# A change to a kernel

A Trainium2 kernel in raw Bass. Each change is traced through the code before it is run; then its result is given, and at the end why.

## The inputs

From the reference program:

~~~python
kernel_name = 'mk_perceiver_d1_seqx_r2_0c1513'
~~~

The reference program's inputs, by name, type and shape:

~~~text
x: float32 [16, 64, 512]
ctx_1024: float32 [16, 512, 512]
L0_xattn_Wq: float32 [512, 512]
L0_xattn_bq: float32 [512]
L0_xattn_Wk: float32 [512, 512]
L0_xattn_bk: float32 [512]
L0_xattn_Wv: float32 [512, 512]
L0_xattn_bv: float32 [512]
L0_xattn_Wo: float32 [512, 512]
L0_xattn_bo: float32 [512]
L0_attn_Wqkvg: float32 [2048, 512]
L0_attn_bqkvg: float32 [2048]
L0_attn_wave_frequency: float32 [16]
L0_attn_wave_damping: float32 [16]
L0_attn_wave_phase: float32 [16]
L0_attn_field_coupling: float32 [16, 16]
L0_attn_Wout: float32 [512, 512]
L0_attn_bout: float32 [512]
L0_ffn_W1: float32 [2048, 512]
L0_ffn_b1: float32 [2048]
L0_ffn_W2: float32 [512, 2048]
L0_ffn_b2: float32 [512]
~~~

## The kernel

This version passes the check below. Parts that the changes do not touch are left out, as marked.

~~~python
from contextlib import ExitStack
from concourse import bass, mybir
F32 = mybir.dt.float32
F32R = mybir.dt.float32r
I8 = mybir.dt.int8
ALU = mybir.AluOpType
ACT = mybir.ActivationFunctionType
AX = mybir.AxisListType
P = 128
B, T, D = 16, 64, 512
S = 512
SC = S // P
# ... lines 13 to 17 left out
NT = B * T // P
DC = D // P
FC = FF // P
# ... lines 21 to 32 left out
def perceiver_kernel(nc, x, ctx, wq, wk, wv, woT, bo, wgT, bg, freq, damp, phase, coup, woutT, bout, w1T, w2T, b2,
                     small, out):
    st = ExitStack()
    with st:
        def sb(name, shape, dt=F32):
            return st.enter_context(nc.sbuf_tensor(name, shape, dt))
        def sem(name):
# ... lines 40 to 69 left out
        lag_lo = sb("lag_lo", [P, T], F32R)
        lag_none = sb("lag_none", [P, T])
# ... lines 72 to 74 left out
        ident = sb("ident", [P, P])
        ones = sb("ones", [P, 1])
        mask8 = sb("mask8", [P, E8])
        xn = sb("xn", [P, 2, D])
# ... lines 79 to 89 left out
        ctok = sb("ctok", [P, NT])
# ... lines 91 to 98 left out
        (ctxr,), (wgraw,), (wk_lo,), (qfT, conv), (wst,) = region(
            [("ctxr", [P, 4, SC, D], F32)],
            [("wgraw", [P, 4, DC, D], F32)],
            [("wk_lo", [P, DC, D], F32R)],
            [("qfT", [P, DC, B * T], F32), ("conv", [P, NT, D], F32)],
            [("wst", [P, 4, FF], F32)])
        (ctx2,), \
            (xn6, targ, tdec, habs, cpr, wpar, wtmp, cpl, tpos), \
            (wv_hi, wv_lo, wgq_lo), (toe_hi, toe_lo, _, woutraw), (wave_hi, wave_lo) = region(
            [("ctx2", [P, 4, SC, D], F32)],
# ... lines 109 to 111 left out
            [("wv_hi", [P, DC, D], F32R), ("wv_lo", [P, DC, D], F32R), ("wgq_lo", [P, DC, D], F32R)],
            [("toe_hi", [P, H, P], F32R), ("toe_lo", [P, H, P], F32R), ("apart", [P, DC, D], F32),
             ("woutraw", [P, DC, D], F32)],
            [("wave_hi", [P, DC, B * T], F32R), ("wave_lo", [P, DC, B * T], F32R)])
        (m1_hi, m1_lo), (mt, wk_hi), (wgq_hi,), (wout_hi, wout_lo) = region(
            [("m1_hi", [P, DC, D], F32R), ("m1_lo", [P, DC, D], F32R)],
            [("mt", [P, 4, S], F32), ("wk_hi", [P, DC, D], F32R)],
            [("wgq_hi", [P, DC, D], F32R)],
            [("wout_hi", [P, DC, D], F32R), ("wout_lo", [P, DC, D], F32R)])
        (wkraw, wqraw), (qT,), (wgg_hi, wgg_lo) = region(
            [("wkraw", [P, DC, D], F32), ("wqraw", [P, DC, D], F32)],
            [("qT", [P, DC, B * T], F32)],
            [("wgg_hi", [P, DC, D], F32R), ("wgg_lo", [P, DC, D], F32R)])
        ((wvo_hi, wvo_lo, s_t, work, prob, at, amsb, amt_hi, amt_lo),
# ... lines 126 to 128 left out
         (wab, turns, sum_k, sum_q, bias_x)) = region(
            [("wvo_hi", [P, DC, D], F32R), ("wvo_lo", [P, DC, D], F32R),
             ("s_t", [P, S], F32), ("work", [P, S], F32), ("prob", [P, S], F32), ("at", [P, 2, SC, T], F32),
# ... lines 132 to 140 left out
        bank = [st.enter_context(nc.psum_tensor(f"bank{n}", [P, 512], F32)) for n in range(8)]
        small_in, bo_in, wo_in, wv_in = map(sem, ("small_in", "bo_in", "wo_in", "wv_in"))
        wst_in = [sem(f"wst_in{n}") for n in range(3)]
        wab_in = [sem(f"wab_in{n}") for n in range(3)]
        wqk_in = [sem(f"wqk_in{n}") for n in range(DC)]
        x_in = [sem(f"x_in{n}") for n in range(4)]
        ctx_in = [sem(f"ctx_in{n}") for n in range(8)]
        kvb_in, wout_in, bout_in, b2_in, stored = map(sem, ("kvb_in", "wout_in", "bout_in", "b2_in", "stored"))
        wg_in = [sem(f"wg_in{n}") for n in range(4)]
        pool_step, dve_step = sem("pool_step"), sem("dve_step")
        consts, par_in, tpos_ok = sem("consts"), sem("par_in"), sem("tpos_ok")
        ln_stats, ln_var, ln_rstd, ln_ready, xn_turned, xt_hi_ok, xt_lo_ok = map(sem, (
            "ln_stats", "ln_var", "ln_rstd", "ln_ready", "xn_turned", "xt_hi_ok", "xt_lo_ok"))
        m1_ps, m1_hi_ok, m1_lo_ok, wvo_ps, wvo_hi_ok, wvo_lo_ok = map(sem, (
            "m1_ps", "m1_hi_ok", "m1_lo_ok", "wvo_ps", "wvo_hi_ok", "wvo_lo_ok"))
        sums_ok, sumq_ok, qbias_ps, qbias_ok, u_ps, ctok_sum, ctok_ok, xbias_ps, xbias_ok, xres_ok = map(sem, (
            "sums_ok", "sumq_ok", "qbias_ps", "qbias_ok", "u_ps", "ctok_sum", "ctok_ok", "xbias_ps", "xbias_ok",
            "xres_ok"))
        abs_ok, abssum_ps, scale_ok, scaled_ok, tern_ok = map(sem, (
            "abs_ok", "abssum_ps", "scale_ok", "scaled_ok", "tern_ok"))
        q_ps, q_ok = sem("q_ps"), sem("q_ok")
# ... lines 162 to 168 stand in the diff
            "prob_turned", "at_ok", "am_ps", "am_ok", "amt_ps", "amt_hi_ok", "amt_lo_ok",
            "att_ps", "x1_ok"))
        wg_hi_ok, wg_lo_ok = ([sem(f"wg_{part}_ok{n}") for n in range(4)] for part in ("hi", "lo"))
        k_ps, v_ps, kb_ok, kact_ok, kfeat_ok, vb_ok, dep_ok, dep_hi_ok, dep_lo_ok = map(sem, (
            "k_ps", "v_ps", "kb_ok", "kact_ok", "kfeat_ok", "vb_ok", "dep_ok", "dep_hi_ok", "dep_lo_ok"))
        wq_ps, qact_ok, qf_ok, wg_ps, gate_ok, qg_ok = map(sem, (
            "wq_ps", "qact_ok", "qf_ok", "wg_ps", "gate_ok", "qg_ok"))
        conv_odd_ok = sem("conv_odd_ok")
        toe_zero, toe_in, lag_ok, conv_ps, conv_ok, conv_turned, cvt_hi_ok, cvt_lo_ok, mixed, wave_ok, \
            wave_hi_ok, wave_lo_ok = map(sem, (
                "toe_zero", "toe_in", "lag_ok", "conv_ps", "conv_ok", "conv_turned", "cvt_hi_ok", "cvt_lo_ok",
                "mixed", "wave_ok", "wave_hi_ok", "wave_lo_ok"))
        wout_hi_ok, wout_lo_ok, bout_ok, out_ps, x2_ok, b2_ok = map(sem, (
            "wout_hi_ok", "wout_lo_ok", "bout_ok", "out_ps", "x2_ok", "b2_ok"))
        w1s_ok, w2s_ok, up_ps, gelu_ok, g_hi_ok, g_lo_ok, down_used, last_down, final_ok = map(sem, (
# ... lines 184 to 190 left out
        def token(t):
            return slice(t * P, t * P + P)
# ... lines 193 to 200 left out
        def ctx_tile(b):
            return (ctxr if b % 8 < 4 else ctx2)[:, b % 4, :, :]
        def w_chunk(k):
            q = k % 4
            return rows(w1T)[:, q, :] if k < 4 else rows(w2T)[:, 4 * q:4 * q + 4, :]
        def w_place(k, at):
            return at if k < 4 else at.rearrange("p (c n) -> p c n", c=4)
# ... lines 208 to 216 stand in the diff
            return 4 + t if t < 4 else t - 2
        def first_xn(t):
# ... lines 219 to 225 stand in the diff
        @block.sync
        def _(sp):
            def first_loads(o):
                sp.dma_start(wqraw[:, o, :], rows(wq)[:, o, :]).then_inc(wqk_in[o], 16)
# ... lines 230 to 248 left out
            for b in range(B):
                if b == 4:
                    sp.wait_ge(ctok_ok, 1)
                    sp.wait_ge(mix_ok, 1)
                    sp.wait_ge(norm_ok, 1)
                if b >= 8:
                    sp.wait_ge(am_ps, b // 2 - 3)
                sp.dma_start(ctx_tile(b), rows(ctx[b])).then_inc(ctx_in[b % 8], 16)
# ... lines 257 to 264 left out
                if b == 4:
                    sp.wait_ge(lag_ok, 2)
                    sp.wait_ge(tpos_ok, 5)
                    for m, part in enumerate((lag_hi, lag_lo)):
                        sp.dma_start(lags[m, :, T:2 * T], lag_none[0:H, :]).then_inc(lag_put, 16)
                        sp.dma_start(lags[m, :, 0:T], f(part[0:H, :])).then_inc(lag_put, 16)
            for n in range(4):
                sp.wait_ge(am_ps, 5 + n // 2)
# ... lines 273 to 285 left out
            for m, part in enumerate((toe_hi, toe_lo)):
                shifted = bass.AP(tensor=lags.tensor, offset=m * H * 2 * T, ap=[[1, T], [2 * T, H], [1, T]])
                for q in range(2):
                    sp.dma_start(f(part[q * T:q * T + T, :, (1 - q) * T:(1 - q) * T + T]),
# ... lines 290 to 298 left out
        def _(pool):
            steps = [0]
            def link(ins):
                steps[0] += 1
                ins.then_inc(pool_step, 1)
                pool.wait_ge(pool_step, steps[0])
            link(pool.memset(ident[:, :], 0.0))
            pool.affine_select(out=ident[:, :], in_=ident[:, :], compare_op=ALU.not_equal, fill=1.0, base=0,
# ... lines 307 to 315 left out
            pool.iota(tpos[:, NC:CT], pattern=[[1, 1]], base=T - 1, channel_multiplier=-1,
# ... lines 317 to 331 left out
                                   ALU.mult).then_inc(ln_rstd, 1)
            for t in range(NT):
                rstd(t)
            def attn_bias(t):
# ... lines 336 to 341 stand in the diff
                rstd(NT + t)
            pool.wait_ge(k_ps, NT)
            pool.wait_ge(v_ps, NT)
            for m, buf in enumerate((toe_hi, toe_lo)):
                for q in range(2):
                    if m or q:
                        pool.wait_ge(toe_zero, 2 * m + q)
                    pool.memset(f(buf[q * T:q * T + T, :, q * T:q * T + T]), 0.0).then_inc(toe_zero, 1)
# ... lines 350 to 379 left out
        def _(act):
            def ln_apply(n, t, to):
                act.wait_ge(ln_rstd, 2 * n + 2)
                act.activation(to, resid[:, t, :], ACT.Identity, bias=ln_nb[:, n:n + 1],
                               scale=ln_rs[:, n:n + 1]).then_inc(ln_ready, 1)
            def xt_part(n, t, src):
                act.wait_ge(xn_turned, n + 1)
                act.activation(xt_hi[:, :, token(t)], src[:, :].rearrange("p (c n) -> p c n", c=DC),
                               ACT.Copy).then_inc(xt_hi_ok, 1)
# ... lines 389 to 391 left out
            act.activation(cpl[0:H, :], cpl[0:H, :], ACT.Exp, bias=nmax[0:H, :], scale=1.0,
                           accum_out=rsum[0:H, :]).then_inc(cexp_ok, 1)
            def m1_hi_part(e):
                act.wait_ge(m1_ps, e + 1)
                act.activation(m1_hi[:, e, :], bank[e][:, :], ACT.Copy).then_inc(m1_hi_ok, 1)
            def wvo_hi_part(d):
                act.wait_ge(wvo_ps, d + 1)
                act.activation(wvo_hi[:, d, :], wvo_bank(d)[:, :], ACT.Copy).then_inc(wvo_hi_ok, 1)
# ... lines 400 to 402 left out
            def first_xt(ts):
                for t in ts:
                    xt_part(t, t, turn_bank(t))
            def q_part(n):
                d, h = q_piece(n)
                act.wait_ge(q_ps, n + 1)
                act.activation(qT[:, d, half(h)], q_bank(n)[:, :], ACT.Identity, bias=qbias[:, d:d + 1],
                               scale=1.0).then_inc(q_ok, 1)
# ... lines 411 to 435 left out
            act.activation(targ[:, :, :], targ[:, :, :], ACT.Sin, bias=half_pi[:, :], scale=-1.0).then_inc(cos_ok, 1)
# ... lines 437 to 440 left out
            abs_part(6)
            q_part(6)
            q_part(7)
# ... lines 444 to 454 stand in the diff
                    act.wait_ge(exp_ok, p)
                    act.wait_ge(topk, 8 * p - 6)
                else:
                    act.wait_ge(ctok_ok, 1)
                act.activation(s_t[:, :], bank[2 + p % 2][:, :], ACT.Identity, bias=ctok[:, p:p + 1],
                               scale=1.0).then_inc(scores_ok, 1)
            def keep_exp(p):
                act.wait_ge(nmax_ok, p + 1)
                if p:
                    act.wait_ge(prob_turned, p)
                act.activation(prob[:, :], s_t[:, :], ACT.Exp, bias=nmax[:, :], scale=SCALE).then_inc(exp_ok, 1)
            def at_part(p):
                act.wait_ge(prob_turned, p + 1)
                if p:
                    act.wait_ge(am_ps, p)
                act.activation(at[:, :, :, :], bank[4][:, :].rearrange("p (c b n) -> p b c n", c=SC, b=2),
                               ACT.Copy).then_inc(at_ok, 1)
            def am_part(p):
                act.wait_ge(am_ps, p + 1)
                if p:
                    act.wait_ge(amt_ps, p)
                act.activation(amsb[:, :], bank[5][:, :], ACT.Copy).then_inc(am_ok, 1)
            def amt_hi_part(p):
                act.wait_ge(amt_ps, p + 1)
                if p:
# ... lines 480 to 544 stand in the diff
                v = wst[:, wst_slot(k), :]
                act.activation(v, v, ACT.Copy, scale=winv[:, 2 + k // 4:3 + k // 4]).then_inc(scaled_ok, 1)
            for t in range(NT):
                act.wait_ge(kb_ok, t + 1)
                if t >= 2:
# ... lines 550 to 555 stand in the diff
                scale_part(t)
                act.wait_ge(dep_ok, t + 1)
                act.activation(dep_hi[:, t, :], xn[:, t % 2, :], ACT.Copy).then_inc(dep_hi_ok, 1)
# ... lines 559 to 561 left out
            for n in range(2 * DC):
                c, tokens = piece(n)
                act.wait_ge(wq_ps, n + 1)
                act.activation(qfT[:, c, tokens], bank[4 + n % 4][:, :], ACT.Relu, bias=bqg[:, 0, c:c + 1],
# ... lines 566 to 570 left out
                act.activation(xn[:, n % 2, :], bank[4 + n % 4][:, :], ACT.Exp, bias=bqg[:, 0, c:c + 1],
                               scale=1.0).then_inc(qact_ok, 1)
            act.wait_ge(tern_ok, 8)
            for h in range(0, H, 2):
                act.wait_ge(conv_ps, h + 1)
                act.activation(dep_view(conv, h), bank[h % 4][:, 0:256].rearrange("p (n c e) -> p n c e", n=NT, c=DC),
                               ACT.Copy).then_inc(conv_ok, 1)
            def ln3(t):
                n = 2 * NT + t
                if t >= 2:
                    act.wait_ge(xn_turned, n - 1)
                ln_apply(n, t, xn[:, t % 2, :])
            for n in range(2 * DC + 1):
                if n < 2 * DC:
# ... lines 585 to 588 left out
                    act.activation(gate[:, n % 2, :], bank[6 + n % 2][:, :], ACT.Sigmoid, bias=bqg[:, 1, c:c + 1],
# ... lines 590 to 593 left out
                    act.activation(cvt_hi[:, n % 2, :], bank[n % 2][:, :], ACT.Copy).then_inc(cvt_hi_ok, 1)
                if n:
                    c, tokens = piece(n - 1)
                    act.wait_ge(wave_ok, n)
                    act.activation(wave_hi[:, c, tokens], qfT[:, c, tokens], ACT.Copy).then_inc(wave_hi_ok, 1)
                if n == 0:
                    act.wait_ge(wout_in, 16)
                    act.wait_ge(wq_ps, 2 * DC)
                    act.activation(wout_hi[:, :, :], woutraw[:, :, :], ACT.Copy).then_inc(wout_hi_ok, 1)
# ... lines 603 to 607 left out
            for t in range(6):
                xt_part(2 * NT + t, t, bank[2 + t % 2])
                if t < 5:
                    ln3(t + 2)
            for n in range(2 * FC):
# ... lines 613 to 617 left out
                act.activation(g32[:, n % 2, :], bank[n % 2][:, :], ACT.Gelu, bias=b1c[:, n % FC:n % FC + 1],
                               scale=1.0).then_inc(gelu_ok, 1)
                if n < 2:
                    xt_part(2 * NT + 6 + n, 6 + n, bank[2 + n % 2])
        @block.vector
        def _(dve):
            steps = [0]
            def link(ins):
                steps[0] += 1
                ins.then_inc(dve_step, 1)
# ... lines 628 to 638 left out
            def xt_lo_part(n, t, src):
                dve.wait_ge(xt_hi_ok, n + 1)
                dve.tensor_tensor(xt_lo[:, :, token(t)], src[:, :].rearrange("p (c n) -> p c n", c=DC),
                                  f(xt_hi[:, :, token(t)]), ALU.subtract).then_inc(xt_lo_ok, 1)
# ... lines 643 to 711 left out
            def token_part(t):
                dve.wait_ge(u_ps, 1)
                if t != 6:
                    dve.wait_ge(ctok_sum, (t + 2) % NT)
                dve.scalar_tensor_tensor(out=sum_q[:, :], in0=bank[5][:, :], scalar=1.0, in1=first_xn(t),
                                         op0=ALU.mult, op1=ALU.mult, accum_out=ctok[:, t:t + 1]).then_inc(ctok_sum, 1)
# ... lines 718 to 723 left out
            def xbias_part():
                dve.wait_ge(xbias_ps, 1)
                dve.wait_ge(bo_in, 16)
                dve.wait_ge(ctok_sum, 2)
                dve.tensor_tensor(xn[:, 1, :], bias_x[:, :], bank[7][:, :], ALU.add).then_inc(xbias_ok, 1)
            def mix_part():
# ... lines 730 to 734 left out
                dve.tensor_tensor(mix_lo[:, :], cpr[:, :], f(mix_hi[:, :]), ALU.subtract).then_inc(mix_ok, 1)
# ... lines 736 to 750 left out
            def norm_part():
# ... lines 752 to 756 left out
                dve.tensor_tensor(klag[:, :], klag[:, :], rnorm[:, :], ALU.mult).then_inc(norm_ok, 1)
# ... lines 758 to 760 left out
            dve.wait_ge(ctok_sum, NT)
            dve.tensor_scalar(ctok[:, :], ctok[:, :], qbias[:, DC:DC + 1], None, ALU.add).then_inc(ctok_ok, 1)
            dve.wait_ge(ctok_ok, 1)
            def wvo_lo_part(d):
                dve.wait_ge(wvo_hi_ok, d + 1)
                dve.tensor_tensor(wvo_lo[:, d, :], wvo_bank(d)[:, :], f(wvo_hi[:, d, :]),
                                  ALU.subtract).then_inc(wvo_lo_ok, 1)
            def scales():
                dve.wait_ge(abssum_ps, 1)
                spread = bank[5][0:H, T:2 * T]
                dve.tensor_copy(lag_hi[0:H, :], spread).then_inc(lag_ok, 1)
                dve.wait_ge(lag_ok, 1)
                dve.tensor_tensor(lag_lo[0:H, :], spread, f(lag_hi[0:H, :]), ALU.subtract).then_inc(lag_ok, 1)
                link(dve.tensor_reduce(winv[:, 0:2], bank[5][:, 0:2 * DC].rearrange("p (n k) -> p n k", n=2), AX.X,
                                       ALU.add))
                link(dve.tensor_scalar(winv[:, 0:2], winv[:, 0:2], 1.0 / (FF * D), 1e-8, ALU.mult, ALU.max))
                dve.reciprocal(winv[:, 2:4], winv[:, 0:2]).then_inc(scale_ok, 1)
# ... lines 778 to 782 left out
            def split_lo(n, lo, hi, a=0, b=DC):
                for c in range(a, b):
                    dve.wait_ge(wg_hi_ok[n], c + 1)
                    dve.tensor_tensor(lo[:, c, :], wgraw[:, w_slot(n), c, :], f(hi[:, c, :]),
                                      ALU.subtract).then_inc(wg_lo_ok[n], 1)
            def add_att(p):
                dve.wait_ge(xres_ok, p + 1)
                dve.wait_ge(att_ps, p + 1)
                dve.wait_ge(rinv_ok, p + 1)
                dve.scalar_tensor_tensor(out=resid[:, p, :], in0=bank[6][:, :], scalar=rinv[:, p:p + 1],
                                         in1=resid[:, p, :], op0=ALU.mult, op1=ALU.add).then_inc(x1_ok, 1)
            def ln2_stats(t):
                dve.wait_ge(x1_ok, t + 1)
                layer_stats(NT + t, t)
            def top8(p, k):
                src = work if k else s_t
                if k:
                    dve.wait_ge(topk, 8 * p + 2 * k)
                else:
                    dve.wait_ge(scores_ok, p + 1)
                    if p:
                        dve.wait_ge(topk, 8 * p)
                dve.max(mx8[:, k, :], src[:, :]).then_inc(topk, 1)
                dve.wait_ge(topk, 8 * p + 2 * k + 1)
                if k == 0:
                    dve.tensor_scalar(nmax[:, :], mx8[:, 0, 0:1], -SCALE, None, ALU.mult).then_inc(nmax_ok, 1)
                dve.match_replace(work[:, :], mx8[:, k, :], src[:, :], GONE).then_inc(topk, 1)
            def kept_part(p):
                dve.wait_ge(exp_ok, p + 1)
                dve.wait_ge(topk, 8 * p + 8)
                dve.scalar_tensor_tensor(out=prob[:, :], in0=work[:, :], scalar=GONE, in1=prob[:, :],
                                         op0=ALU.is_equal, op1=ALU.mult, accum_out=rsum[:, :]).then_inc(kept_ok, 1)
            def rinv_part(p):
                dve.wait_ge(kept_ok, p + 1)
                dve.reciprocal(rinv[:, p:p + 1], rsum[:, :]).then_inc(rinv_ok, 1)
# ... lines 818 to 871 stand in the diff
                dve.wait_ge(dep_hi_ok, t + 1)
                dve.tensor_tensor(dep_lo[:, t, :], xn[:, t % 2, :], f(dep_hi[:, t, :]),
                                  ALU.subtract).then_inc(dep_lo_ok, 1)
            for t in range(NT):
                feat = xn[:, t % 2, :]
                dve.wait_ge(k_ps, t + 1)
                dve.tensor_tensor(k_raw[:, t, :], bank[2 * (t % 2)][:, :], bkb[:, :], ALU.add).then_inc(kb_ok, 1)
                if t:
# ... lines 880 to 889 stand in the diff
                dve.wait_ge(kfeat_ok, t + 1)
                dve.wait_ge(vb_ok, t + 1)
                dve.tensor_tensor(feat, feat, v_raw[:, t, :], ALU.mult).then_inc(dep_ok, 1)
            deposit(NT - 1)
            ternary(NT - 1)
            def q_feature(n):
                c, tokens = piece(n)
                dve.wait_ge(qact_ok, 2 * n + 2)
                dve.scalar_tensor_tensor(out=qfT[:, c, tokens], in0=xn[:, n % 2, :], scalar=1.0, in1=qfT[:, c, tokens],
# ... lines 899 to 943 left out
            for t, turned in ((3, (0,)), (4, (1, 2)), (5, (3,)), (6, (4,)), (7, (5,))):
                add_wave(t)
                for r in turned:
                    xt_lo_part(2 * NT + r, r, bank[2 + r % 2])
            for n in range(2 * FC):
# ... lines 949 to 955 left out
                if n < 2:
                    xt_lo_part(2 * NT + 6 + n, 6 + n, bank[2 + n % 2])
# ... lines 958 to 966 left out
        def _(pe):
# ... lines 968 to 971 left out
            def turn(to, tile):
                for c in range(DC):
                    ins = pe.transpose(to[:, token(c)], tile[:, token(c)], ident[:, :])
                return ins
            def m1_step(o):
                pe.wait_ge(wqk_in[o], 32)
                for e in range(DC):
                    ins = pe.matmul(bank[e][:, :], wqraw[:, o, token(e)], wkraw[:, o, :], start=(o == 0),
                                    stop=(o == DC - 1))
                    if o == DC - 1:
                        ins.then_inc(m1_ps, 1)
            def turn_first(t):
# ... lines 984 to 986 left out
                turn(turn_bank(t), first_xn(t)).then_inc(xn_turned, 1)
# ... lines 988 to 995 left out
            for e in range(DC):
                pe.matmul(bank[4][:, e:e + 1], sum_k[:, token(e)], ones[:, :], start=True, stop=True)
            pe.matmul(bank[4][:, DC:DC + 1], bqk1[:, :].to_broadcast([P, P]), ones[:, :], start=True,
                      stop=True).then_inc(qbias_ps, 1)
            def q_product(n):
# ... lines 1001 to 1003 left out
                if n >= 4:
                    pe.wait_ge(q_ok, n - 3)
                for e in range(DC):
                    if n == 0:
                        pe.wait_ge(m1_lo_ok, e + 1)
                    ins = three(q_bank(n)[:, :], m1_hi[:, e, token(d)], m1_lo[:, e, token(d)], xt_hi[:, e, half(h)],
                                xt_lo[:, e, half(h)], e == 0, e == DC - 1)
                ins.then_inc(q_ps, 1)
# ... lines 1012 to 1022 left out
            def coupling():
                pe.wait_ge(cpr_ok, 2)
                pe.wait_ge(xt_lo_ok, 7)
                pe.matmul(bank[6][:, 0:H], cpr[0:H, :], ident[0:H, 0:H], start=True, stop=True).then_inc(coup_ps, 1)
# ... lines 1027 to 1031 left out
            def norms():
                pe.wait_ge(kern_ok, 3)
                pe.wait_ge(qbias_ok, 1)
                pe.matmul(bank[4][:, 0:P], ones[:, :].to_broadcast([P, P]), habs[:, :, :].rearrange("p h c -> p (h c)"),
# ... lines 1036 to 1042 stand in the diff
                          stop=True).then_inc(abssum_ps, 1)
            def wvo_step(d, vs):
                if vs[0] == 0:
# ... lines 1046 to 1056 stand in the diff
                if vs[-1] == DC - 1:
                    ins.then_inc(wvo_ps, 1)
            for n in range(3, 2 * DC):
                if n == 5:
                    coupling()
                if n == 6:
                    x_bias()
                if n == 7:
                    norms()
                q_product(n)
# ... lines 1067 to 1072 stand in the diff
                    if t == 0:
                        pe.wait_ge(wg_lo_ok[0], d + 1)
                    ins = three(bank[2 * (t % 2)][:, :], xt_hi[:, d, token(t)], xt_lo[:, d, token(t)], wk_hi[:, d, :],
                                wk_lo[:, d, :], d == 0, d == DC - 1)
                if ds[-1] == DC - 1:
                    ins.then_inc(k_ps, 1)
# ... lines 1079 to 1085 stand in the diff
                        pe.wait_ge(wg_lo_ok[1], d + 1)
                    ins = three(bank[2 * (t % 2) + 1][:, :], xt_hi[:, d, token(t)], xt_lo[:, d, token(t)],
# ... lines 1088 to 1143 stand in the diff
                ins.then_inc(att_ps, 1)
            def turn_prob(pair):
                pe.wait_ge(kept_ok, pair + 1)
# ... lines 1147 to 1153 stand in the diff
            def ln2_turn(t):
                pe.wait_ge(ln_ready, NT + t + 1)
# ... lines 1156 to 1226 stand in the diff
                c, tokens = piece(n)
                for d in range(DC):
                    ins = three(to, hi[:, d, token(c)], lo[:, d, token(c)], xt_hi[:, d, tokens], xt_lo[:, d, tokens],
                                d == 0, d == DC - 1)
                return ins
            for n in range(2 * DC):
                if n >= 4:
                    pe.wait_ge(qact_ok, 2 * n - 6)
                features(bank[4 + n % 4][:, :], wgq_hi, wgq_lo, n).then_inc(wq_ps, 1)
# ... lines 1236 to 1244 left out
            def wave_out(t):
# ... lines 1246 to 1252 left out
                for c in range(DC):
                    ins = three(bank[4 + t % 2][:, :], wave_hi[:, c, token(t)], wave_lo[:, c, token(t)],
                                wout_hi[:, c, :], wout_lo[:, c, :], c == 0, c == DC - 1)
                ins.then_inc(out_ps, 1)
            def turn3(t):
# ... lines 1258 to 1262 left out
                turn(bank[2 + t % 2], xn[:, t % 2, :]).then_inc(xn_turned, 1)
            pe.wait_ge(wg_lo_ok[3], DC)
            pe.wait_ge(qact_ok, 4 * DC)
            for n in range(2 * DC + 1):
                if n < 2 * DC:
# ... lines 1268 to 1270 left out
                    features(bank[6 + n % 2][:, :], wgg_hi, wgg_lo, n).then_inc(wg_ps, 1)
# ... lines 1272 to 1276 left out
                    for k in range(4):
                        ins = pe.transpose(bank[n % 2][:, token(k)], conv[:, 4 * h + k, token(c)], ident[:, :])
                    ins.then_inc(conv_turned, 1)
# ... lines 1280 to 1292 left out
            def down(n):
# ... lines 1294 to 1299 left out
                for k in range(4):
# ... lines 1301 to 1304 left out
                    pe.matmul(to, g_lo[:, n % 2, token(k)], w2s[:, n % 2, :], start=(c == 0), stop=False)
                    ins = pe.matmul(to, g_hi[:, n % 2, token(k)], w2s[:, n % 2, :], start=False, stop=(c == FC - 1))
                    if n == 2 * FC - 1:
                        ins.then_inc(last_down, 1)
                    elif k == 3:
                        ins.then_inc(down_used, 1)
            for n in range(2 * FC + 1):
                if n < 2 * FC:
# ... lines 1313 to 1316 left out
                    for d in range(DC):
                        pe.matmul(bank[n % 2][:, :], w1s[:, n % 2, d, :], xt_lo[:, d, half(n // FC)], start=(d == 0),
                                  stop=False)
                        ins = pe.matmul(bank[n % 2][:, :], w1s[:, n % 2, d, :], xt_hi[:, d, half(n // FC)],
                                        start=False, stop=(d == DC - 1))
                    ins.then_inc(up_ps, 1)
# ... lines 1323 to 1326 left out
def kernel(x, ctx_1024, L0_xattn_Wq, L0_xattn_bq, L0_xattn_Wk, L0_xattn_bk, L0_xattn_Wv, L0_xattn_bv, L0_xattn_Wo,
# ... lines 1328 to 1355 left out
    ins = {}
    for name, v in arrays.items():
        arrays[name] = v = np.ascontiguousarray(v)
        ins[name] = nc.dram_tensor(name, v.shape, mybir.dt.from_np(v.dtype), kind="ExternalInput").ap()
# ... lines 1360 to 1364 left out
~~~

## The check

Each version is built for the chip and then run in the instruction-level simulator with its race detector on. The run must end, and the outputs must be finite and agree with the reference within bounds. A version can fail by a data race, a semaphore race, a deadlock, NaN or inf, wrong values, a read of memory that it has not written, or a refusal by the build. The simulator fills memory that was never written with NaN and refuses most reads of bytes that still belong to an earlier tile.

## Change 1, to the kernel above

~~~diff
--- before.py
+++ after.py
@@ -162,7 +162,7 @@
         sp_u, lag_put, arg_ok, cos_ok, dec_ok, kern_ok, norm_ps, norm_ok = map(sem, (
             "sp_u", "lag_put", "arg_ok", "cos_ok", "dec_ok", "kern_ok", "norm_ps", "norm_ok"))
         cmax_ok, cexp_ok, cpr_ok, coup_ps, mix_ok = map(sem, ("cmax_ok", "cexp_ok", "cpr_ok", "coup_ps", "mix_ok"))
-        ctx_turned, mt_ok, scored, scores_ok = map(sem, ("ctx_turned", "mt_ok", "scored", "scores_ok"))
+        ctx_turned, mt_ok, mt1_ok, scored, scores_ok = map(sem, ("ctx_turned", "mt_ok", "mt1_ok", "scored", "scores_ok"))
         topk, nmax_ok, exp_ok, kept_ok, rinv_ok = map(sem, (
             "topk", "nmax_ok", "exp_ok", "kept_ok", "rinv_ok"))
         prob_turned, at_ok, am_ps, am_ok, amt_ps, amt_hi_ok, amt_lo_ok, att_ps, x1_ok = map(sem, (
@@ -208,9 +208,9 @@
         def w_slot(n):
             return n
         def ln2_bank(t):
-            return bank[(4, 4, 4, 4, 4, 1, 4, 5)[t]]
+            return bank[(4, 4, 4, 4, 4, 3, 4, 5)[t]]
         def ln2_xn(t):
-            return xn[:, t % 2 if t >= 5 else 0, :]
+            return xn[:, 1 if t == 7 else 0, :]
         def piece(n):
             return n % DC, half(n // DC)
         def down_bank(t):
@@ -219,7 +219,11 @@
             return xn6[:, t, :] if t < NT - 2 else xn[:, t - NT + 2, :]
         lags = nc.dram_tensor("lags", (2, H, 2 * T), F32, kind="Internal").ap()
         def wvo_bank(d):
-            return bank[6 + d % 2]
+            return bank[(4, 5, 6, 4)[d]]
+        def ctx_bank(j):
+            return bank[(0, 1, 3, 6, 0, 1, 3, 7)[j]]
+        def copied(i, j):
+            return 7 * i + max(j, 1)
         def wst_slot(k):
             return 1 + k % 3
         block = st.enter_context(nc.Block())
@@ -336,6 +340,7 @@
                 pool.wait_ge(xbias_ok, 1)
                 pool.wait_ge(ln_ready, t + 1)
                 pool.tensor_tensor(resid[:, t, :], resid[:, t, :], xn[:, 1, :], ALU.add).then_inc(xres_ok, 1)
+            pool.wait_ge(ctok_ok, 1)
             for t in range(NT):
                 attn_bias(t)
             for t in range(NT):
@@ -444,11 +449,11 @@
             def split_hi(n, hi, a, b):
                 act.wait_ge(wg_in[n], 16)
                 act.activation(hi[:, a:b, :], wgraw[:, w_slot(n), a:b, :], ACT.Copy).then_inc(wg_hi_ok[n], b - a)
-            def mt_part(g):
-                act.wait_ge(ctx_turned, g + 1)
-                if g >= 4:
-                    act.wait_ge(scored, g // 2 - 1)
-                act.activation(mt[:, g % 4, :], bank[g % 2][:, :], ACT.Copy).then_inc(mt_ok, 1)
+            def mt_part(i, j):
+                act.wait_ge(ctx_turned, 2 * DC * i + j + 1)
+                if i or j >= 4:
+                    act.wait_ge(scored, DC * i - 1 + j // 2)
+                act.activation(mt[:, j % 4, :], ctx_bank(j)[:, :], ACT.Copy).then_inc(mt_ok, 1)
             def scores_part(p):
                 act.wait_ge(scored, DC * (p + 1))
                 if p:
@@ -480,65 +485,56 @@
                     act.wait_ge(att_ps, p)
                 act.activation(amt_hi[:, :], bank[7][:, :], ACT.Copy).then_inc(amt_hi_ok, 1)
             def ln2_apply(t):
-                if t:
-                    act.wait_ge(xn_turned, NT + (t if t < 6 else t - 1))
-                if t == 5:
+                if t == 7:
                     act.wait_ge(xres_ok, NT)
+                elif t:
+                    act.wait_ge(xn_turned, NT + t)
                 ln_apply(NT + t, t, ln2_xn(t))
             for i in range(NT):
-                g = 2 * DC * i
-                mt_part(g)
-                if i >= 1:
-                    scores_part(i - 1)
                 if i == 1:
-                    wvo_hi_part(1)
-                mt_part(g + 1)
-                if i == 2:
-                    wvo_hi_part(3)
-                if i >= 1:
-                    keep_exp(i - 1)
-                mt_part(g + 2)
+                    wvo_hi_part(2)
+                if i >= 2:
+                    am_part(i - 2)
+                mt_part(i, 0)
+                mt_part(i, 2)
+                mt_part(i, 3)
+                if i >= 2:
+                    amt_hi_part(i - 2)
                 if i >= 3:
-                    ln2_apply(i - 3)
-                mt_part(g + 3)
+                    xt_part(NT + i - 3, i - 3, ln2_bank(i - 3))
                 if i == 0:
                     abs_part(7)
-                if i >= 2:
-                    am_part(i - 2)
-                mt_part(g + 4)
-                if i < 2:
-                    wvo_hi_part(2 * i)
-                mt_part(g + 5)
-                if i >= 3:
-                    xt_part(NT + i - 3, i - 3, ln2_bank(i - 3))
-                if i >= 2:
-                    amt_hi_part(i - 2)
-                mt_part(g + 6)
+                    wvo_hi_part(0)
+                if i == 1:
+                    wvo_hi_part(3)
                 if i == NT - 1:
-                    split_hi(0, wk_hi, 0, DC // 2)
-                mt_part(g + 7)
-                if i == NT - 1:
-                    split_hi(0, wk_hi, DC // 2, DC)
+                    split_hi(0, wk_hi, 0, DC)
+                mt_part(i, 4)
+                mt_part(i, 5)
+                mt_part(i, 6)
+                mt_part(i, 7)
                 if i >= 1:
                     at_part(i - 1)
-            scores_part(7)
-            keep_exp(7)
-            ln2_apply(5)
+                if i >= 2:
+                    ln2_apply(i - 2)
+                scores_part(i)
+                keep_exp(i)
+                if i == 0:
+                    wvo_hi_part(1)
             am_part(6)
             xt_part(NT + 5, 5, ln2_bank(5))
+            split_hi(1, wv_hi, 0, DC // 2)
             amt_hi_part(6)
-            split_hi(1, wv_hi, 0, DC // 2)
+            split_hi(1, wv_hi, DC // 2, DC)
             at_part(7)
-            split_hi(1, wv_hi, DC // 2, DC)
-            ln2_apply(6)
+            act.wait_ge(scored, DC * NT)
+            split_hi(2, wgq_hi, 0, DC)
+            split_hi(3, wgg_hi, 0, DC)
             am_part(7)
             amt_hi_part(7)
+            ln2_apply(6)
             xt_part(NT + 6, 6, ln2_bank(6))
-            act.wait_ge(scored, DC * NT)
-            split_hi(2, wgq_hi, 0, DC)
             ln2_apply(7)
-            xt_part(NT + 7, 7, ln2_bank(7))
-            split_hi(3, wgg_hi, 0, DC)
             def scale_part(k):
                 act.wait_ge(scale_ok, 1)
                 act.wait_ge(wst_in[k % 3], 16 * (k // 3 + 1))
@@ -550,6 +546,8 @@
                     act.wait_ge(dep_lo_ok, t - 1)
                 if t < 2:
                     act.wait_ge(xn_turned, 2 * NT - 1 + t)
+                if t == 1:
+                    xt_part(NT + 7, 7, ln2_bank(7))
                 act.activation(xn[:, t % 2, :], k_raw[:, t, :], ACT.Exp).then_inc(kact_ok, 1)
                 act.wait_ge(kact_ok, 2 * t + 1)
                 act.activation(k_raw[:, t, :], k_raw[:, t, :], ACT.Relu).then_inc(kact_ok, 1)
@@ -818,54 +816,54 @@
             def amt_lo_part(p):
                 dve.wait_ge(amt_hi_ok, p + 1)
                 dve.tensor_tensor(amt_lo[:, :], bank[7][:, :], f(amt_hi[:, :]), ALU.subtract).then_inc(amt_lo_ok, 1)
+            def mt1_part(i):
+                dve.wait_ge(ctx_turned, 2 * DC * i + 2)
+                if i:
+                    dve.wait_ge(scored, DC * i - 1)
+                dve.tensor_copy(mt[:, 1, :], ctx_bank(1)[:, :]).then_inc(mt1_ok, 1)
             for i in range(NT):
-                if i >= 3:
-                    add_att(i - 3)
-                    ln2_stats(i - 3)
-                if i == 0:
-                    wvo_lo_part(0)
-                if i == 1:
-                    wvo_lo_part(1)
-                    scales()
-                if i == 2:
-                    wvo_lo_part(3)
-                if i >= 1:
-                    top8(i - 1, 0)
-                    top8(i - 1, 1)
                 if i == 1:
                     wvo_lo_part(2)
                 if i >= 1:
                     top8(i - 1, 2)
+                mt1_part(i)
+                if i == 0:
+                    wvo_lo_part(0)
+                if i >= 2:
+                    amt_lo_part(i - 2)
+                if i >= 1:
                     top8(i - 1, 3)
                     kept_part(i - 1)
                 if i >= 3:
                     xt_lo_part(NT + i - 3, i - 3, ln2_bank(i - 3))
-                if i >= 2:
-                    amt_lo_part(i - 2)
                 if i >= 1:
                     rinv_part(i - 1)
-            add_att(5)
-            ln2_stats(5)
-            split_lo(0, wk_lo, wk_hi)
-            top8(7, 0)
-            top8(7, 1)
-            xt_lo_part(NT + 5, 5, ln2_bank(5))
+                if i == 1:
+                    wvo_lo_part(3)
+                    scales()
+                if i >= 2:
+                    add_att(i - 2)
+                    ln2_stats(i - 2)
+                if i == NT - 1:
+                    split_lo(0, wk_lo, wk_hi)
+                top8(i, 0)
+                top8(i, 1)
+                if i == 0:
+                    wvo_lo_part(1)
             top8(7, 2)
             top8(7, 3)
+            kept_part(7)
             amt_lo_part(6)
-            kept_part(7)
+            xt_lo_part(NT + 5, 5, ln2_bank(5))
             rinv_part(7)
-            dve.wait_ge(am_ps, NT - 1)
-            split_lo(1, wv_lo, wv_hi, 0, DC // 2)
+            split_lo(1, wv_lo, wv_hi)
+            dve.wait_ge(am_ps, NT)
+            split_lo(2, wgq_lo, wgq_hi)
             add_att(6)
+            amt_lo_part(7)
             ln2_stats(6)
-            split_lo(1, wv_lo, wv_hi, DC // 2, DC)
-            amt_lo_part(7)
-            xt_lo_part(NT + 6, 6, ln2_bank(6))
-            dve.wait_ge(am_ps, NT)
             add_att(7)
             ln2_stats(7)
-            split_lo(2, wgq_lo, wgq_hi)
             dve.wait_ge(kvb_in, 32)
             dve.wait_ge(att_ps, NT)
             def deposit(t):
@@ -880,10 +878,12 @@
                     deposit(t - 1)
                     ternary(t - 1)
                 else:
-                    xt_lo_part(NT + 7, 7, ln2_bank(7))
+                    xt_lo_part(NT + 6, 6, ln2_bank(6))
                     split_lo(3, wgg_lo, wgg_hi)
                 dve.wait_ge(v_ps, t + 1)
                 dve.tensor_tensor(v_raw[:, t, :], bank[2 * (t % 2) + 1][:, :], bvb[:, :], ALU.add).then_inc(vb_ok, 1)
+                if t == 1:
+                    xt_lo_part(NT + 7, 7, ln2_bank(7))
                 dve.wait_ge(kact_ok, 2 * t + 2)
                 dve.scalar_tensor_tensor(out=feat, in0=feat, scalar=1.0, in1=k_raw[:, t, :], op0=ALU.min,
                                          op1=ALU.add).then_inc(kfeat_ok, 1)
@@ -1036,7 +1036,7 @@
                           start=True, stop=True).then_inc(norm_ps, 1)
             def totals():
                 pe.wait_ge(abs_ok, 2 * DC)
-                pe.wait_ge(ctok_sum, NT)
+                pe.wait_ge(wvo_lo_ok, 2)
                 pe.wait_ge(norm_ok, 1)
                 pe.transpose(bank[5][0:H, T:2 * T], klag[0:T, :], ident[0:T, 0:T])
                 pe.matmul(bank[5][:, 0:2 * DC], ones[:, :].to_broadcast([P, P]), wabs[:, :], start=True,
@@ -1046,11 +1046,13 @@
                     if d == 0:
                         pe.wait_ge(wo_in, 16)
                         pe.wait_ge(wv_in, 16)
-                        pe.wait_ge(mix_ok, 1)
+                        pe.wait_ge(norm_ok, 1)
                     elif d == 1:
-                        pe.wait_ge(xbias_ok, 1)
+                        pe.wait_ge(ctok_sum, NT)
+                    elif d == 2:
+                        pe.wait_ge(mt_ok, copied(0, 3))
                     else:
-                        pe.wait_ge(wvo_lo_ok, d - 1)
+                        pe.wait_ge(wvo_lo_ok, 1)
                 for v in vs:
                     ins = pe.matmul(wvo_bank(d)[:, :], wvraw[:, v, token(d)], woraw[:, v, :], start=(v == 0),
                                     stop=(v == DC - 1))
@@ -1067,6 +1069,8 @@
             def k_product(t, ds):
                 if ds[0] == 0:
                     pe.wait_ge(xt_lo_ok, NT + t + 1)
+                    if t == 1:
+                        pe.wait_ge(scores_ok, NT)
                     if t >= 2:
                         pe.wait_ge(kb_ok, t - 1)
                 for d in ds:
@@ -1079,7 +1083,7 @@
             def v_product(t):
                 if t >= 2:
                     pe.wait_ge(vb_ok, t - 1)
-                if t == 0:
+                if t == 1:
                     pe.wait_ge(xt_lo_ok, NT + 6)
                 for d in range(DC):
                     if t == 0:
@@ -1088,56 +1092,75 @@
                                 wv_hi[:, d, :], wv_lo[:, d, :], d == 0, d == DC - 1)
                 ins.then_inc(v_ps, 1)
             def chunk(i, j):
-                g, b, d = 2 * DC * i + j, 2 * i + j % 2, j // 2
+                b, d = 2 * i + j % 2, j // 2
                 if d == 0:
                     pe.wait_ge(ctx_in[b % 8], 16 * (b // 8 + 1))
-                if g < 2:
-                    pe.wait_ge(q_ok, g + 5)
+                if j == 3:
+                    if i == 0:
+                        pe.wait_ge(mix_ok, 1)
+                    elif i == 1:
+                        pe.wait_ge(wvo_lo_ok, 3)
+                    elif i == 2:
+                        pe.wait_ge(mt_ok, copied(1, 3))
+                    else:
+                        pe.wait_ge(x1_ok, i - 2)
+                elif j == 7:
+                    if i == 0:
+                        pe.wait_ge(xbias_ok, 1)
+                    elif i == 1:
+                        pe.wait_ge(mt_ok, copied(0, 7))
+                    else:
+                        pe.wait_ge(amt_lo_ok, i - 1)
+                elif j == 5:
+                    pe.wait_ge(mt1_ok, i + 1)
+                elif j >= 4:
+                    pe.wait_ge(mt_ok, copied(i, j - 4))
+                elif i:
+                    pe.wait_ge(mt_ok, copied(i - 1, j + 4))
                 else:
-                    pe.wait_ge(mt_ok, g - 1)
+                    pe.wait_ge(q_ok, (5, 6, 8)[j])
                 for c in range(SC):
-                    ins = pe.transpose(bank[g % 2][:, token(c)], ctx_tile(b)[:, c, token(d)], ident[:, :])
+                    ins = pe.transpose(ctx_bank(j)[:, token(c)], ctx_tile(b)[:, c, token(d)], ident[:, :])
                 ins.then_inc(ctx_turned, 1)
-            def score(s):
-                pair, d = s // DC, s % DC
-                pe.wait_ge(mt_ok, 2 * s + 2)
+            def score(pair, d):
+                pe.wait_ge(mt_ok, copied(pair, 2 * d + (d > 0)))
                 if d == 0:
-                    if pair < 2:
-                        pe.wait_ge(q_ok, 7 + pair)
+                    pe.wait_ge(mt1_ok, pair + 1)
+                    if pair:
+                        pe.wait_ge(scores_ok, pair)
                     else:
-                        pe.wait_ge(scores_ok, pair - 1)
+                        pe.wait_ge(q_ok, 2 * DC)
                 for par in range(2):
                     b = 2 * pair + par
-                    ins = pe.matmul(bank[2 + pair % 2][par * T:par * T + T, :], qT[:, d, b * T:b * T + T],
-                                    mt[:, (2 * s + par) % 4, :], start=(d == 0), stop=(d == DC - 1))
+                    ins = pe.matmul(bank[2][par * T:par * T + T, :], qT[:, d, b * T:b * T + T],
+                                    mt[:, (2 * d + par) % 4, :], start=(d == 0), stop=(d == DC - 1))
                 ins.then_inc(scored, 1)
-            def weigh(pair, cs):
-                if cs[0] == 0:
-                    pe.wait_ge(at_ok, pair + 1)
-                    if pair == 0:
-                        pe.wait_ge(lag_ok, 2)
-                        pe.wait_ge(scale_ok, 1)
-                    else:
-                        pe.wait_ge(am_ok, pair)
-                for c in cs:
+            def weigh(pair):
+                pe.wait_ge(at_ok, pair + 1)
+                if pair == 0:
+                    pe.wait_ge(lag_ok, 2)
+                    pe.wait_ge(scale_ok, 1)
+                else:
+                    pe.wait_ge(am_ok, pair)
+                for c in range(SC):
                     for par in range(2):
                         ins = pe.matmul(bank[5][par * T:par * T + T, :], at[:, par, c, :],
                                         ctx_tile(2 * pair + par)[:, c, :], start=(c == 0), stop=(c == SC - 1))
-                if cs[-1] == SC - 1:
-                    ins.then_inc(am_ps, 1)
+                ins.then_inc(am_ps, 1)
             def join(pair):
                 pe.wait_ge(am_ok, pair + 1)
-                if pair:
+                pe.wait_ge(mt_ok, copied(min(pair + 1, NT - 1), 7))
+                if pair == NT - 1:
                     pe.wait_ge(amt_lo_ok, pair)
-                else:
-                    pe.wait_ge(wvo_lo_ok, DC)
                 turn(bank[7], amsb).then_inc(amt_ps, 1)
             def project(pair):
                 pe.wait_ge(amt_lo_ok, pair + 1)
-                if pair:
+                if pair == 0:
+                    pe.wait_ge(wvo_lo_ok, DC)
+                if pair < NT - 2:
+                    pe.wait_ge(mt_ok, copied(pair + 2, 3))
+                else:
                     pe.wait_ge(x1_ok, pair)
-                else:
-                    pe.wait_ge(wvo_lo_ok, DC)
                 for d in range(DC):
                     ins = three(bank[6][:, :], amt_hi[:, token(d)], amt_lo[:, token(d)], wvo_hi[:, d, :],
                                 wvo_lo[:, d, :], d == 0, d == DC - 1)
@@ -1147,7 +1170,7 @@
                 if pair:
                     pe.wait_ge(at_ok, pair)
                 else:
-                    pe.wait_ge(norm_ok, 1)
+                    pe.wait_ge(wvo_lo_ok, DC)
                 if pair >= 2:
                     pe.wait_ge(xt_lo_ok, NT + min(pair - 1, 5))
                 turn(bank[4], prob).then_inc(prob_turned, 1)
@@ -1156,71 +1179,58 @@
                 if t < 5:
                     pe.wait_ge(at_ok, t + 2)
                 elif t == 5:
-                    pe.wait_ge(mt_ok, 2 * DC * NT)
+                    pe.wait_ge(mt_ok, copied(NT - 1, 7))
                 elif t == 6:
                     pe.wait_ge(at_ok, NT)
                 else:
                     pe.wait_ge(am_ok, NT)
                 turn(ln2_bank(t), ln2_xn(t)).then_inc(xn_turned, 1)
+            whole = tuple(range(DC))
             for i in range(NT):
-                s0 = DC * i
-                chunk(i, 0)
-                if i:
-                    score(s0 - 1)
-                if i == 1:
-                    totals()
-                chunk(i, 1)
-                if i < 2:
-                    wvo_step(2 * i, (0, 1))
-                else:
-                    weigh(i - 2, (0, 1))
-                chunk(i, 2)
-                score(s0)
-                chunk(i, 3)
-                if i < 2:
-                    wvo_step(2 * i, (2, 3))
-                else:
-                    weigh(i - 2, (2, 3))
-                chunk(i, 4)
-                score(s0 + 1)
-                chunk(i, 5)
-                if i < 2:
-                    wvo_step(2 * i + 1, (0, 1))
+                for j in range(4):
+                    chunk(i, j)
+                if i >= 2:
+                    join(i - 2)
                 if i >= 3:
                     ln2_turn(i - 3)
+                score(i, 0)
+                score(i, 1)
                 if i >= 2:
-                    join(i - 2)
-                chunk(i, 6)
-                score(s0 + 2)
-                chunk(i, 7)
-                if i < 2:
-                    wvo_step(2 * i + 1, (2, 3))
+                    project(i - 2)
+                if i == 0:
+                    wvo_step(0, whole)
+                if i == 1:
+                    wvo_step(3, whole)
+                    totals()
+                for j in range(4, 8):
+                    chunk(i, j)
                 if i >= 1:
                     turn_prob(i - 1)
-                if i >= 2:
-                    project(i - 2)
-            score(DC * NT - 1)
-            weigh(6, (0, 1, 2, 3))
+                score(i, 2)
+                score(i, 3)
+                if i >= 1:
+                    weigh(i - 1)
+                if i == 0:
+                    wvo_step(1, whole)
+                    wvo_step(2, whole)
+            ln2_turn(5)
             k_product(0, (0, 1))
             join(6)
             k_product(0, (2, 3))
-            ln2_turn(5)
-            project(6)
             turn_prob(7)
             k_product(1, (0, 1))
-            weigh(7, (0, 1, 2, 3))
+            weigh(7)
+            project(6)
+            join(7)
             k_product(1, (2, 3))
-            join(7)
+            project(7)
+            v_product(0)
             ln2_turn(6)
-            v_product(0)
-            project(7)
-            k_product(2, (0, 1, 2, 3))
             v_product(1)
             ln2_turn(7)
-            for t in range(3, NT):
-                k_product(t, (0, 1, 2, 3))
-                v_product(t - 1)
-            v_product(NT - 1)
+            for t in range(2, NT):
+                k_product(t, whole)
+                v_product(t)
             pe.wait_ge(wg_lo_ok[2], DC)
             pe.wait_ge(xt_lo_ok, 2 * NT)
             def features(to, hi, lo, n):
~~~

### Trace

1. Hunks in order.
 - New semaphore `mt1_ok`.
 - `ln2_bank(5)` becomes bank 3. `ln2_xn` becomes slot 0 except t=7.
 - `wvo_bank` is 4,5,6,4. New `ctx_bank` is 0,1,3,6,0,1,3,7. `copied` is 7i+max(j,1).
 - Pool gains a `ctok_ok` wait.
 - ACT: `mt_part(i,j)`, `ln2_apply` waits, loop and tail reordered; `xt_part` of LN2 token 7 moves into the feature loop.
 - DVE: `mt1_part`, loop and tail reordered; the `am_ps, NT - 1` wait is gone.
 - PE: `totals`, `wvo_step`, `k_product`, `v_product`, `chunk`, `score`, `weigh`, `join`, `project`, `turn_prob`, `ln2_turn` waits and order.

2. Does `copied` count right? ACT copies j=0,2,3,4,5,6,7, seven per i. After i=0 j=0 `mt_ok`=1, j=2 gives 2, j=3 gives 3, j=7 gives 7; i=7 j=7 gives 56 = 7·7+7. Only ACT increments it, only DVE `mt1_ok`. `ctx_turned` is 8i+j+1, since chunks run 0..7 in order; `mt1_part(i)` waits 8i+2. Counts agree.

3. `mt` slots, j%4. For j=4, ACT waits `scored` 4i+1 (slots 0,1 read); j=6 waits 4i+2. Next i, j=0 waits 4i-1, i.e. score(i-1,2), which read slots 0,1; j=2 waits 4i. Slot 1 has two writers. ACT j=5 waits for score(i,0), which waited `mt1_ok` i+1. DVE's next write waits `scored` 4i-1, behind score(i-1,2), which waited copied(i-1,5). Both write pairs are ordered. Scores wait copied 0,3,5,7 for d=0..3, which matches the slots read.

4. Banks 0, 1, 3. Chunk j=4 waits copied(i,0), j=5 waits `mt1_ok`, j=6 waits copied(i,2); next i j=0,1,2 wait copied(i-1,4/5/6). At i=0 the `q_ok` waits 5,6,8 fit pieces 4,5,7 rotating over four banks, as `q_ok, n - 3` implies. `q_bank` itself is left out.

5. Bank 6. i=0: `mix_ok`, coupling drained. wvo_step(2) waits copied(0,3). i=1: `wvo_lo_ok` 3, which is part 2. i=2: copied(1,3). Then project(0) waits copied(2,3). i=3: `x1_ok` 1, add_att(0). i=7: `x1_ok` 5, project(4) drained; project(5) waits copied(7,3); project(6) `x1_ok` 6; project(7) `x1_ok` 7. No overlap.

6. Bank 7. i=0 `xbias_ok`, i=1 copied(0,7), i=2 `amt_lo_ok` 1 after join(0), and join(0) waits copied(1,7). join(6) waits copied(7,7), and join(7) waits `amt_lo_ok` 7. The ACT reader precedes the DVE one through `amt_hi_ok`. Ordered.

7. Banks 4, 5, 2. wvo 0 in bank 4 waits `norm_ok`; wvo 3 waits `wvo_lo_ok` 1; turn_prob(0) waits `wvo_lo_ok` 4. At i=3 ln2_turn(0) waits `at_ok` 2, then turn_prob(2) waits `xt_lo_ok` NT+1. At i=7 ln2_turn(4) waits `at_ok` 6 and turn_prob(6) NT+5. ln2_turn(6) waits `at_ok` 8. Bank 5: wvo 1 waits `ctok_sum` 8, `totals` waits `wvo_lo_ok` 2, weigh(0) waits `scale_ok`, later ones `am_ok`, ln2_turn(7) `am_ok` 8. Bank 2: score(pair,0) waits `scores_ok` pair; k_product(1) waits 8.

8. Tail banks. ln2_turn(5) in bank 3 waits copied(7,7), ahead of k_product(0) in bank 0 and v_product(0) in bank 1. v_product(1) in bank 3 waits `xt_lo_ok` NT+6, which covers LN2 token 5.

9. Is the removed `am_ps, NT - 1` wait needed? `wv_lo` is slot 1 of the `ctx2` space, last read by weigh(6). `split_lo(1)` waits `wg_hi_ok[1]`; ACT issues that split after `am_part(6)`, which waited `am_ps` 7. The order is carried transitively. `wgq_lo` (slot 2, pair 7) keeps `am_ps, NT`. `wgq_hi` over `mt` and `wgg_hi` over `qT` follow `scored` 32. `wk_lo` over `wgraw` slot 0 is an in-place subtraction after the hi part.

10. `s_t`, `work`, `prob` are now first written at i=0. They share a region with `wab`, `sum_q`, `bias_x`. `scores_part(0)` follows `abs_part(7)` on ACT and the `ctok_ok` wait; `xbias_ok` was taken by chunk(0,7) before `scored` 4. `work` and `prob` follow `scores_ok` or `nmax_ok`. Within one queue, the Trainium skill gives ScalarE strict FIFO.

11. `xn`. `ln2_apply(t)` for t=1..6 waits `xn_turned` NT+t, i.e. turn t-1 of slot 0. t=7 writes slot 1 after `xres_ok` 8, so Pool's bias reads are over. The feature Exp waits 15 for slot 0 (turn 6) and 16 for slot 1 (turn 7). Good.

12. Cycle check, i=0. PE: chunks, scores 0,1, wvo 0, chunks 4..7, scores 2,3, wvo 1,2. ACT `keep_exp(0)` needs DVE `top8(0,0)`, which needs only `scores_ok` 1; then `wvo_hi_part(1)` and DVE `wvo_lo_part(1)`. i=1: chunk 3 needs `wvo_lo_ok` 3; ACT starts with `wvo_hi_part(2)`, DVE with `wvo_lo_part(2)`. DVE then reaches mt1(1), kept(0), wvo_lo(3), scales; PE has run wvo 3 and totals. SP's `lag_ok` 2 wait needs nothing from i=2.

13. Middle trip, i=4. ACT am(2) needs weigh(2), done at the end of PE i=3. join(2), amt_hi(2), amt_lo(2), project(2), add_att(2), stats, Pool rstd, ln2_apply(2): each depends on an earlier point. `xt_part` of 1 uses ln2_apply(1) from i=3. at(3) needs turn_prob(3), which needs kept(3) and xt_lo(1). No cycle.

14. Tail. ACT am(6), xt(5), splits, amt_hi(6) after join(6), at(7) after turn_prob(7). DVE kept(7) precedes amt_lo(6), so turn_prob(7) is free. weigh(7), am(7) with `amt_ps` 7, join(7), add_att(6), amt_lo(7), project(7), add_att(7), ln2 6 and 7. k_product(7) needs `xt_lo_ok` 16, reached at DVE t=1 after ACT `xt_part` at t=1, whose `kb_ok` 2 comes from k_product(1). It advances.

15. Legality: `dve.tensor_copy` from PSUM to fp32 SBUF is allowed by the Trainium skill's PSUM page. Pool's `ctok_ok` wait rests on DVE work before the loop, which waits on no `xres_ok` in the printed lines.

16. Weighing: the riskiest new access is DVE's `mt[:, 1, :]` from bank 1 beside ACT's copies. It closes with `pe.wait_ge(mt1_ok, i + 1)` in chunk 5 and `dve.wait_ge(scored, DC * i - 1)`. Hidden `q_bank`, region members and SP waits leave a small remainder. The forecast is a pass.

Verdict before the run: it passes the check (chance of passing: 88 in 100).

### Result

The version failed with a data race.

~~~text
PsumBankConflict: PSUM bank conflict (core 0): PE WRITE(bank3) and the earlier Activation READ(bank3) both use PSUM bank 3, partitions 0-31, and nothing orders them: the earlier instruction is Activation instruction #62 and engine PE is only synchronized with Activation instructions through #61.
Prior Instruction I-650 : ACT Activation wait:S[topk]>=2 out=[dt.float32@s_t_set:[[512, 128], [1, 512]]] in=[dt.float32@bank3_set:[[512, 128], [1, 512]], dt.float32@ctok_set+1:[[8, 128], [1, 1]], 1, 0] func=ActivationFunctionType.Identity  update:S[scores_ok]++1
Current Instruction I-2695 :  PE Matmult wait:S[mt_ok]>=13 out=[dt.float32@bank3_set:[[512, 128], [1, 128]]] in=[dt.float32@ident_set:[[128, 128], [1, 128]], dt.float32@ctx2_set+128:[[8192, 128], [1, 128]]] start_tensor_calc=True stop_tensor_calc=True is_transpose=True tile_size=(128, 128) tile_position=(0, 0) 
~~~

## Trying a fix

The message pairs a PE transpose into `bank3` with an earlier Activation read of it. The write waits `mt_ok` >= 13 = copied(1, 6) and reads `ctx2` at offset 128, so it is chunk(2, 2). The read fills `s_t` after `topk` >= 2 = 8p-6, so it is `scores_part(1)`. The change put every pair's score in `bank[2]` and gave bank 3 to `ctx_bank(2)`, but `scores_part` still reads `bank[2 + p % 2]`. For odd p it copies context transposes instead of scores, and no chunk wait covers that read. Waiting on `scores_ok` in `chunk` would silence the reported race but leave wrong scores. The repair must make reader and writer name one bank; `score` already waits `scores_ok` for bank 2. No other printed line keeps the old parity choice of score bank.

~~~diff
--- before.py
+++ after.py
@@ -462,5 +462,5 @@
                 else:
                     act.wait_ge(ctok_ok, 1)
-                act.activation(s_t[:, :], bank[2 + p % 2][:, :], ACT.Identity, bias=ctok[:, p:p + 1],
+                act.activation(s_t[:, :], bank[2][:, :], ACT.Identity, bias=ctok[:, p:p + 1],
                                scale=1.0).then_inc(scores_ok, 1)
             def keep_exp(p):
~~~

`scores_part(p)` waits `scored` 4(p+1) and now reads the bank that those matmuls filled. `score(p + 1, 0)` waits `scores_ok` p+1 and `k_product(1, ...)` waits `scores_ok` 8, so both rewrites of bank 2 are covered. Bank 3 is left to its chunk copies and the tail. No count or space changes. The risk is a later fault hidden so far, in the reordered tail or in region members and waits that are left out. Chance of passing: 85 in 100.

The patched version passed the check.

The run confirms that one changed read ends the race, and its outputs are within bounds, in the simulator and not on a chip. The patch cures the fault, adds no wait and gives up nothing of the change; no other printed place needs mending. One clause is too wide: "no chunk wait covers that read". `chunk(2, 6)` waits `copied(2, 2)`, a copy issued after `scores_part(1)`, but `chunk(2, 2)` comes first.

## Why change 1 failed

In the passing kernel `score` also alternated `bank[2 + pair % 2]`, while context transposes used only banks 0 and 1, so reader and writer agreed and bank 3 had no context transposes.

A chip is harmed. By the code, odd pairs would take transposed context instead of scores (not run). By the Trainium skill's PSUM page, two engines in one bank and quadrant at once raise `PSUM_COLLISION`. The deciding rule, from the message and that page, is that such accesses need an order.

The trace in hindsight. Step 7 went wrong: "Bank 2: score(pair,0) waits `scores_ok` pair". It checked the writer's wait and assumed that the reader used the same bank. The kernel listing prints the read in `scores_part`, and its index could have been evaluated at p=1.

Step 4 listed bank 3 with its `mt` copies and missed this further ACT reader, so its wait counts, though right, did not cover the bank. Step 8 has the same gap: for `ln2_turn(5)` in bank 3 it cites `copied(7,7)`, yet ACT issues `scores_part(7)`, in the failing version also a bank 3 read, after that copy. Step 10 visited `scores_part` but looked only at its SBUF output. Step 16 then ranked `mt[:, 1, :]` as the riskiest access. The patched version leaves that access as it was and passes.

To carry over. When a change moves a PSUM producer to another bank or gives a freed bank to a new use, find every access to the old and new bank, unchanged functions included, and where its bank index depends on the trip, evaluate it for each case (here an odd and an even trip).
